# A change to a kernel

A Trainium2 kernel in Tile. Each change is traced through the code before it is run; then its result is given, and at the end why.

## The inputs

The reference program's inputs, by name, type and shape:

~~~text
x: float32 [4, 64, 64, 128]
L0_conv_cv1_w: float32 [64, 64]
L0_conv_cv1_g: float32 [64]
L0_conv_cv1_b: float32 [64]
L0_conv_in_proj_w: float32 [256, 64]
L0_conv_dw_w: float32 [3, 3, 1, 128]
L0_conv_dw_b: float32 [128]
L0_conv_x_proj_w: float32 [4, 36, 128]
L0_conv_dt_w: float32 [4, 128, 4]
L0_conv_dt_b: float32 [4, 128]
L0_conv_A_logs: float32 [512, 16]
L0_conv_Ds: float32 [512]
L0_conv_ln_g: float32 [128]
L0_conv_ln_b: float32 [128]
L0_conv_out_proj_w: float32 [64, 128]
L0_conv_cv2_w: float32 [64, 64]
L0_conv_cv2_g: float32 [64]
L0_conv_cv2_b: float32 [64]
L0_conv_bn0_g: float32 [64]
L0_conv_bn0_b: float32 [64]
L0_conv_c1_w: float32 [3, 3, 64, 64]
L0_conv_c1_b: float32 [64]
L0_conv_bn1_g: float32 [64]
L0_conv_bn1_b: float32 [64]
L0_conv_c2_w: float32 [3, 3, 64, 64]
L0_conv_c2_b: float32 [64]
L0_conv_bn2_g: float32 [64]
L0_conv_bn2_b: float32 [64]
L0_conv_c3_w: float32 [64, 64]
L0_conv_c3_b: float32 [64]
L0_conv_cv_w: float32 [64, 64]
L0_conv_cv_g: float32 [64]
L0_conv_cv_b: float32 [64]
L0_conv_cv3_w: float32 [128, 128]
L0_conv_cv3_g: float32 [128]
L0_conv_cv3_b: float32 [128]
L1_conv_ln1_w: float32 [128]
L1_conv_ln1_b: float32 [128]
L1_conv_in_proj_w: float32 [128, 512]
L1_conv_conv_w: float32 [256, 1, 3, 3]
L1_conv_conv_b: float32 [256]
L1_conv_x_proj_w: float32 [4, 40, 256]
L1_conv_dt_w: float32 [4, 256, 8]
L1_conv_dt_b: float32 [4, 256]
L1_conv_A_log: float32 [1024, 16]
L1_conv_Ds: float32 [1024]
L1_conv_onorm_w: float32 [256]
L1_conv_onorm_b: float32 [256]
L1_conv_out_proj_w: float32 [256, 128]
L1_conv_ln2_w: float32 [128]
L1_conv_ln2_b: float32 [128]
L1_conv_fc1_w: float32 [128, 512]
L1_conv_fc1_b: float32 [512]
L1_conv_fc2_w: float32 [512, 128]
L1_conv_fc2_b: float32 [128]
L2_conv_ln1_w: float32 [128]
L2_conv_ln1_b: float32 [128]
L2_conv_ln2_w: float32 [128]
L2_conv_ln2_b: float32 [128]
L2_conv_rel_pos: float32 [9, 8]
L2_conv_d_w1: float32 [392, 128]
L2_conv_d_b1: float32 [128]
L2_conv_d_w2: float32 [128, 1]
L2_conv_d_b2: float32 [1]
L2_conv_r_w1: float32 [392, 128]
L2_conv_r_b1: float32 [128]
L2_conv_r_w2: float32 [128, 1]
L2_conv_r_b2: float32 [1]
L2_conv_v_w: float32 [128, 128]
L2_conv_v_b: float32 [128]
L2_conv_o_w: float32 [128, 128]
L2_conv_o_b: float32 [128]
L2_conv_eml_gamma: float32 [1]
L2_conv_eml_lam: float32 [1]
L2_conv_eml_bias: float32 [1]
L3_conv_qkv_w: float32 [128, 384]
L3_conv_qkv_b: float32 [384]
L3_conv_proj_w: float32 [128, 128]
L3_conv_proj_b: float32 [128]
L3_conv_rpb: float32 [4, 13, 13]
L3_conv_g1_w: float32 [128, 64]
L3_conv_g1_b: float32 [64]
L3_conv_g2_w: float32 [64, 1]
L3_conv_g2_b: float32 [1]
~~~

## The kernel

This version passes the check below. Parts that the changes do not touch are left out, as marked.

~~~python
from contextlib import ExitStack
import numpy as np
import concourse.bass as bass
import concourse.tile as tile
from concourse import mybir
from concourse.masks import make_identity
F32 = mybir.dt.float32
BF16 = mybir.dt.bfloat16
AF = mybir.ActivationFunctionType
ALU = mybir.AluOpType
AX = mybir.AxisListType
PSUM = bass.MemoryType.PSUM
DRAM = bass.MemoryType.DRAM
P = 128
H = 64
HW = 64
L = HW * HW
T = 512
NCH = L // T
ROWS = T // HW
NS = 16
ND = 4
NG = 16
TS = 1024
HALVES = TS // T
NSTEP = L // TS
EPS = 1e-5
NEG = -1e30
RANKS = (4, 8)
TILES = (1, 2)
def image(t):
    return t.rearrange("p (r w) -> p r w", w=HW)
def chunk(c):
    return slice(c * T, (c + 1) * T)
# ... lines 35 to 42 stand in the diff
            nc.sync.dma_start(out=spread, in_=d_spread)
            nc.vector.tensor_copy(self.spread, spread)
        self.ident = pool.tile([P, P], F32, name="ident")
# ... lines 46 to 59 stand in the diff
    def __init__(self, engine, plan, kind):
        self.engine, self.plan, self.kind = engine, plan, kind
    def __getattr__(self, name):
        call = getattr(self.engine, name)
        kind = self.kind
        def counted(*args, **kw):
            out = kw.get("out", args[0] if args else None)
            if kind == "PE":
# ... lines 68 to 72 left out
                    us += 1.3
            else:
                us = (1.0e-3 if name.startswith("tensor_scalar") else 2.3e-3) * columns(out)
            self.plan.enter(kind, us)
            return call(*args, **kw)
        return counted
def columns(t):
    return int(np.prod(t.shape[1:]))
# ... lines 81 to 89 stand in the diff
        self.at = dict(PE=0.0, ACT=0.0, POOL=0.0)
        self.now, self.done = 0.0, 0.0
        self.posted, self.running = [], False
        self.tensor = Counted(nc.tensor, self, "PE")
        self.scalar = Counted(nc.scalar, self, "ACT")
        self.gpsimd = Counted(nc.gpsimd, self, "POOL")
        self.vector, self.sync = nc.vector, nc.sync
    def enter(self, kind, us):
        self.done = self.at[kind] = max(self.at[kind], self.done) + us
    def start(self):
        self.at = dict(PE=0.0, ACT=0.0, POOL=0.0)
# ... lines 101 to 106 left out
    def flush(self, *chains):
        posted, self.posted, held = self.posted, [], set()
        for chain, due, issue in posted:
            if chain in chains or due <= self.now and chain not in held:
                issue()
            else:
                held.add(chain)
                self.posted.append((chain, due, issue))
    def slot(self, u, sums):
        at = self.at
        self.now = u * UNIT
        self.flush()
        at["PE"] = max(at["PE"], self.now) + 1.1
        at["ACT"] = max(at["ACT"], at["PE"]) + 1.1
        at["POOL"] = max(at["POOL"], self.now - 1.2) + 2.4
        at["PE"] += sums
class Lane:
    def __init__(self, plan, gen):
        self.plan, self.gen = plan, gen
        self.next, self.ready, self.count = "", 0.0, 0
    def fits(self, more=0.0):
        plan = self.plan
        for what in self.next.split():
            if what == "SP":
                return self.ready <= plan.now
            kind = "ACT" if what == "TAB" else what
            start = max(plan.at[kind], self.ready)
            if start + USUAL[what] > plan.now + UNIT + SLACK[kind] + more:
                return False
        return True
    def step(self):
        plan = self.plan
        plan.done = max(self.ready, plan.now)
        try:
            self.next = next(self.gen)
        except StopIteration:
            return False
        self.ready = plan.done
        self.count += 1
        if isinstance(self.next, tuple):
            self.next, landed = self.next
            self.ready = max(self.ready, landed)
        return True
class ScanWeights:
    def __init__(self, tc, pool, layer, d_xp, d_dtw, d_av):
# ... lines 152 to 162 stand in the diff
        self.a = av[:, 0:n]
        nc.scalar.activation(self.a, self.a, AF.Exp)
        nc.vector.tensor_scalar_mul(self.a, self.a, -1.0)
        self.dtb = av[:, n : n + ND * nct].rearrange("p (k t) -> p k t", k=ND)
# ... lines 167 to 176 stand in the diff
        ]
NU = ND * NSTEP * NG
AHEAD = 22
class Scans:
    def __init__(self, tc, C, pool, psum, dram, tasks, plan):
        self.tc, self.nc, self.C, self.plan = tc, tc.nc, C, plan
        self.pool, self.psum, self.dram, self.tasks = pool, psum, dram, tasks
        self.live, self.later = {}, []
# ... lines 185 to 188 left out
    def view(t, k, c, part, parts):
        n = TS // parts
        at = c * TS + part * n
        if k % 2 == 0:
            return image(t[:, at : at + n])
        return t.rearrange("p (h w) -> p w h", w=HW)[:, at // HW : (at + n) // HW, :]
    def tile(self, name, bufs, tag=None, shape=(P, TS), dtype=F32):
        return self.pool.tile(list(shape), dtype, name=name, tag=tag or name, bufs=bufs)
    def bank(self):
        return self.psum.tile([P, T], F32, name="mp", tag="mp", bufs=1)
    def fetch(self, t):
# ... lines 200 to 205 stand in the diff
                cols = slice(c * TS, (c + 1) * TS)
                self.nc.sync.dma_start(out=xc[:, cols], in_=t.xcd[i][:, cols])
                yield
    def prepare(self, t, step):
        nc, W, half, post = self.plan, t.W, self.half, self.plan.post
        begin = self.plan.now
        k, c = t.steps[step]
        R = W.rank
        rows = R + 2 * NS
        xd = self.tile("xd", 1, shape=(P, T))
        if t.first is None:
            xdd = t.xdd[step] = self.dram.tile(
                [rows, TS], F32, name="xdd", tag=f"xdd{W.layer}", bufs=(4, 2 * len(t.steps))[W.layer]
            )
            ps = self.bank()
            for ti in range(W.nct):
                for i in range(HALVES):
                    nc.tensor.matmul(
                        image(ps[i * H : (i + 1) * H, :]),
                        W.xp[:, ti, k, :],
                        self.view(t.xc[ti], k, c, i, HALVES),
# ... lines 227 to 233 stand in the diff
                    nc.sync.dma_start(out=xdd[:, half(i)], in_=xd[i * H : i * H + rows, :])
            post("prep", store_xd)
            ready = max(self.plan.done, self.plan.now) + LANDING
            yield "PE"
        else:
            xdd, ready = t.first.xdd[step], begin
            for i in range(HALVES):
                nc.sync.dma_start(out=xd[i * H : i * H + R, :], in_=xdd[0:R, half(i)])
            yield "PE", self.plan.now + LANDING
        out = t.prepared[step] = {}
# ... lines 244 to 249 left out
        bias = W.dtb[:, k, t.ct : t.ct + 1]
        delta, low = self.tile("delta", 1), self.tile("low", 1)
        for i in range(HALVES):
            ps = self.bank()
            nc.tensor.matmul(
                ps,
                W.dtw[i * H : i * H + R, k, t.ct * P : (t.ct + 1) * P],
                xd[i * H : i * H + R, :],
# ... lines 258 to 261 left out
            nc.scalar.activation(low[:, half(i)], ps, AF.Abs, bias=bias)
            nc.scalar.activation(delta[:, half(i)], ps, AF.Relu, bias=bias)
            yield "PE" if i + 1 < HALVES else "ACT"
        nc.scalar.activation(low, low, AF.Exp, scale=-1.0)
        yield "ACT"
        nc.scalar.activation(low, low, AF.Ln, bias=1.0)
        yield "POOL"
        nc.gpsimd.tensor_add(delta, delta, low)
        yield "ACT POOL"
        parts = self.tile("parts", 1, shape=(P, 3, TS), dtype=BF16)
# ... lines 272 to 277 stand in the diff
        yield "ACT"
        nc.scalar.copy(parts[:, 1, :], delta)
        yield "POOL"
        nc.gpsimd.tensor_sub(parts[:, 2, :], delta, parts[:, 1, :])
        def own(part, j):
            if j == part == 0:
                out["delta"] = self.tile("dp", 2, shape=(96, 4, TS), dtype=BF16)
            nc.sync.dma_start(
                out=out["delta"][32 * part : 32 * part + 32, j, :], in_=parts[32 * j : 32 * j + 32, part, :]
            )
        for i in range(12):
            j, part = divmod(i, 3)
            post("rep", lambda part=part, j=j: own(part, j), begin + (9 + 0.7 * i) * UNIT)
        yield ""
    def unit(self, u):
        n, i = divmod(u, NU)
        step, g = divmod(i, NG)
        jj, j = divmod(g, 4)
        t = self.tasks[n]
# ... lines 297 to 304 stand in the diff
        t, step, jj, j, g = self.unit(u)
        dbu = self.live["dbu", u] = self.tile("dbu", 3)
        self.nc.gpsimd.tensor_mul(dbu, self.live.pop(("dub", u)), t.prepared[step]["B"])
    def decay(self, u):
        t, step, jj, j, g = self.unit(u)
        dp = t.prepared[step]["delta"]
        da = self.live["da", u] = self.psum.tile([P, TS], F32, name="da", tag="da", bufs=2)
        for i in range(HALVES):
            cols = self.half(i)
            self.nc.tensor.matmul(da[:, cols], self.C.spread[:, jj, :], dp[:, j, cols], start=True, stop=True)
        at = (t.steps[step][0] * t.W.nct + t.ct) * NG + g
        self.nc.scalar.activation(da, da, AF.Exp, scale=t.W.a[:, at : at + 1])
    def scan(self, u):
        nc = self.nc
        t, step, jj, j, g = self.unit(u)
        back = t.steps[step][0] >= 2
        way = slice(None, None, -1) if back else slice(None)
        if g == 0:
            t.states[step] = self.tile("state", 2, shape=(P, NG))
        da, dbu = self.live.pop(("da", u)), self.live.pop(("dbu", u))
        nc.vector.tensor_tensor_scan(
# ... lines 326 to 328 left out
            0.0 if step % NSTEP == 0 else t.states[step - 1][:, g : g + 1],
# ... lines 330 to 332 left out
        if step % NSTEP < NSTEP - 1:
            end = 0 if back else TS - 1
            nc.vector.tensor_copy(t.states[step][:, g : g + 1], da[:, end : end + 1])
        hc = self.live["hc", u] = self.tile("hc", 6)
        nc.vector.tensor_mul(hc, da, t.prepared[step]["C"])
    def sum_so_far(self, u, i):
        t, step, jj, j, g = self.unit(u)
        k, c = t.steps[step]
        if i == 0:
            self.live["yps"] = self.psum.tile([P, TS], F32, name="yps", tag="yps", bufs=1)
        if k == 0:
            if step == 0 and i == 0:
                t.skip = self.tile("skip", 1, shape=(P, P))
                self.nc.vector.tensor_scalar_mul(t.skip, self.C.ident, t.W.dsum[:, t.ct : t.ct + 1])
            lhs, rhs = t.skip, t.xc[t.ct]
        else:
            lhs, rhs = self.C.ident, t.y
        out = image(self.live["yps"][:, self.half(i)])
        self.nc.tensor.matmul(out, lhs, self.view(rhs, k, c, i, HALVES), start=True, stop=False)
    def add_up(self, u, i):
        for v in range(u - 3, u + 1):
            t, step, jj, j, g = self.unit(v)
# ... lines 355 to 361 stand in the diff
            )
            if i == HALVES - 1:
                del self.live["hc", v]
    def keep(self, u):
        nc = self.nc
        t, step, jj, j, g = self.unit(u)
        if g != NG - 1:
            return
        k, c = t.steps[step]
        if step == 0:
            t.y = self.pool.tile([P, L], F32, name="y", tag="y", bufs=1)
        nc.scalar.copy(self.view(t.y, k, c, 0, 1), image(self.live.pop("yps")))
        if step == len(t.steps) - 1:
            for c in range(NSTEP):
                cols = slice(c * TS, (c + 1) * TS)
                self.later.append(lambda t=t, cols=cols: nc.sync.dma_start(out=t.yd[:, cols], in_=t.y[:, cols]))
# ... lines 378 to 390 stand in the diff
                self.keep(u - 2)
            if 0 <= u + 3 < total:
                self.times_b(u + 3)
            if 0 <= u + 2 < total:
                self.decay(u + 2)
            if u >= 0 and u % NG in (2, 3):
                self.sum_so_far(u, u % NG - 2)
            if u >= 0 and u % 4 == 3:
                self.add_up(u, 0)
            if u > 0 and u % 4 == 0:
                self.add_up(u - 1, 1)
            self.plan.slot(u, (1.6 if u % 4 in (0, 3) else 0.0) + (2.1 if u % NG in (2, 3) else 0.0))
            ahead, rest = divmod(u + AHEAD, NG)
            if rest == 0:
                while pieces.step():
                    pass
# ... lines 407 to 428 stand in the diff
            self.later.pop(0)()
class Side:
    def __init__(self, tc, C, pool, psum, dram, x_in, d0, d1, plan):
        self.tc, self.nc, self.C = tc, plan, C
        self.storing, self.free = set(), {}
        self.pool, self.psum, self.dram = pool, psum, dram
        nc = self.nc
        self.fold = self.tile("fold", shape=(P, 32))
        nc.vector.tensor_copy(self.fold, C.ident[:, 0:32])
        for i in range(1, 4):
            nc.vector.tensor_add(self.fold, self.fold, C.ident[:, 32 * i : 32 * i + 32])
# ... lines 440 to 455 left out
        for i in range(2):
            bias, g, b = (v[:, 4 + 3 * i + j : 5 + 3 * i + j] for j in range(3))
            nc.vector.scalar_tensor_tensor(self.cb[:, i : i + 1], bias, g, b, ALU.mult, ALU.add)
# ... lines 459 to 467 left out
        ps = self.bank()
# ... lines 469 to 474 left out
        ps = self.bank()
# ... lines 476 to 484 left out
        for b in range(nb):
            for layer in range(2):
                for ct in range(TILES[layer]):
                    key = layer, b, ct
                    self.xcd[key] = dram.tile([P, L], F32, name=f"xcd{layer}{b}{ct}")
                    self.yd[key] = dram.tile([P, L], F32, name=f"yd{layer}{b}{ct}")
                    self.xid[key] = dram.tile([P, L], F32, name=f"xid{layer}{b}{ct}")
                    self.szd[key] = dram.tile([P, L], F32, name=f"szd{layer}{b}{ct}")
            self.catd[b] = dram.tile([H, L], F32, name=f"catd{b}")
            self.ld[b] = [dram.tile([H, L], F32, name=f"ld{b}{i}") for i in range(2)]
    def tile(self, name, tag=None, shape=(P, T), bufs=1):
        if (tag or name) in self.storing:
            self.flush()
        return self.pool.tile(list(shape), F32, name=name, tag=tag or name, bufs=bufs)
    def bank(self):
        return self.psum.tile([P, T], F32, name="ms", tag="ms", bufs=1)
    def store(self, tag, out, in_):
        self.storing.add(tag)
        if self.nc.running:
            self.free[tag] = max(self.nc.done, self.nc.now) + LANDING
        self.nc.post("side", lambda: self.nc.sync.dma_start(out=out, in_=in_))
    def flush(self):
        self.nc.flush("side")
        self.storing.clear()
    def when(self, hint, tag):
        return hint, self.free.get(tag, 0.0)
    def weights(self, src):
        self.flush()
# ... lines 513 to 519 left out
    def fetch(self, name, src):
        t = self.tile(name, bufs=2)
        self.nc.sync.dma_start(out=t, in_=src)
        self.landed = self.nc.now + LANDING
        return t
# ... lines 525 to 527 left out
    def tap(self, ps, lhs, pad, row, dx, **kw):
        out, at = slice(max(1 - dx, 0), min(HW + 1 - dx, HW)), slice(max(dx - 1, 0), min(HW - 1 + dx, HW))
        self.nc.tensor.matmul(image(ps)[:, :, out], lhs, pad[:, row : row + ROWS, at], **kw)
    def rows(self, pad, part, src, first, count):
        nc = self.nc
        a, b = max(first, 0), min(first + count, HW)
        if a > first:
            nc.gpsimd.memset(pad[part, 0 : a - first, :], 0.0)
        if b < first + count:
            nc.gpsimd.memset(pad[part, b - first : count, :], 0.0)
        nc.sync.dma_start(out=pad[part, a - first : b - first, :], in_=image(src)[:, a:b, :])
    def halves(self, load):
        tiles = []
        def start(n):
            pad = self.tile("pad", shape=(P, HW // 2 + 2, HW), bufs=2)
            load(pad, n)
            tiles.append((pad, self.nc.now + ROWS_LANDING))
        start(0)
        return tiles, start
    def depthwise(self, w, bias, src, dst):
        nc, n = self.nc, 32
        yield "SP POOL"
        self.flush()
# ... lines 551 to 556 left out
        def load(pad, m):
            i, half = divmod(m, 2)
            for dy in range(3):
                self.rows(pad, slice(dy * n, (dy + 1) * n), src[i * n : (i + 1) * n], half * HW // 2 + dy - 1, HW // 2)
        tiles, start = self.halves(load)
        for m in range(8):
            i, half = divmod(m, 2)
# ... lines 564 to 576 left out
            self.act(o, ps, AF.Silu, bias=bias[:, i : i + 1])
            self.store("o", self.across(dst, i * n, n, 4 * half), o)
    def conv(self, w, src):
        lo, hi = slice(0, H), slice(H, P)
        yield "SP"
        self.flush()
        def load(pad, half):
            self.rows(pad, hi, src, half * HW // 2 - 1, HW // 2 + 2)
            self.rows(pad, lo, src, half * HW // 2, HW // 2)
        tiles, start = self.halves(load)
# ... lines 587 to 600 left out
    def centered(self, xs, i):
        C, ps = self.C, self.bank()
        if len(xs) == 1:
            self.nc.tensor.matmul(ps, C.cen128, xs[0], start=True, stop=True)
        else:
            for n, x in enumerate(xs):
                self.nc.tensor.matmul(ps, C.cen256 if n == i else C.neg256, x, start=n == 0, stop=n == 1)
        return ps
    def norm(self, xs, out, then):
        nc, C = self.nc, self.C
        ds, sqs = [], []
        for i in range(len(xs)):
            ps = self.centered(xs, i)
# ... lines 614 to 617 left out
            if len(xs) == 1:
                sq = self.tile("sq")
                nc.scalar.activation(sq, ps, AF.Square)
                sqs.append(sq)
            yield "ACT" if i + 1 == len(xs) > 1 else "PE"
        if len(xs) > 1:
            for x, d in zip(xs, ds):
                nc.scalar.activation(x, d, AF.Square)
                sqs.append(x)
            yield "PE"
# ... lines 628 to 638 stand in the diff
            nc.gpsimd.tensor_mul(d, d, rs)
            out.append(d)
            yield then if d is ds[-1] else "POOL"
    def pre0(self, b):
        nc = self.nc
        wt = self.weights(self.d0a[:, 0 : 3 * P])
        cv12, inp = wt[:, 0:P], wt[0:H, P : 3 * P]
        lo, hi = slice(0, H), slice(H, P)
        x = self.fetch("x", self.x0[b, :, chunk(0)])
        for c in range(NCH):
# ... lines 649 to 651 left out
            if c + 1 < NCH:
                x = self.fetch("x", self.x0[b, :, chunk(c + 1)])
            yield self.when("TAB", "d0")
            rl = self.tile("d0")
            self.act(rl, ps, AF.Silu, scale=self.cv12g, bias=self.cv12b)
            yield "PE POOL"
            l = self.tile("sq")
# ... lines 659 to 665 left out
            self.store("sq", self.ld[b][0][:, chunk(c)], l[hi])
# ... lines 667 to 674 left out
    def convs(self, b):
# ... lines 676 to 678 left out
        c3, cw = wt[:, 0:H], wt[:, H:].rearrange("p (n t c) -> p n t c", n=2, t=6)
        lo, hi = slice(0, H), slice(H, P)
        for i in range(2):
            for item in self.conv(cw[:, i], self.ld[b][i]):
# ... lines 683 to 687 left out
                nc.scalar.activation(l, ps, AF.Relu, scale=self.bn12g[i], bias=self.cb[:, i : i + 1])
                if i == 0:
                    self.store("d0", self.across(self.ld[b][1], 0, H, c), l)
# ... lines 691 to 698 left out
                nc.scalar.activation(o, ps, AF.Relu, bias=self.c3b)
                self.store("o", self.across(self.catd[b], 0, H, c), o)
                yield "PE"
    def post0(self, b):
        nc = self.nc
        lo, hi = slice(0, H), slice(H, P)
        wt = self.weights(self.d0b)
        cv, outp, cv3 = wt[lo, 0:H], wt[:, H : 2 * H], wt[:, P : 2 * P]
        y = self.fetch("x", self.yd[0, b, 0][:, chunk(0)])
        yield "PE", self.landed
        for c in range(NCH):
# ... lines 710 to 715 left out
            x = self.fetch("x", self.x0[b, :, chunk(c)])
            if c + 1 < NCH:
                y = self.fetch("x", self.yd[0, b, 0][:, chunk(c + 1)])
            (n,) = ns
            nc.scalar.activation(n, n, AF.Identity, scale=self.lng, bias=self.lnb)
# ... lines 721 to 726 left out
            r = self.tile("sq")
# ... lines 728 to 732 left out
            self.act(cat[hi], ps[hi, :], AF.Silu, scale=self.cvg[hi], bias=self.cvb[hi])
# ... lines 734 to 738 left out
            self.act(o, ps, AF.Silu, scale=self.cv3g, bias=self.cv3b)
# ... lines 740 to 743 left out
    def pre1(self, b):
        nc = self.nc
        inp = self.weights(self.w1a)
        x = self.fetch("x", self.x1[b, :, chunk(0)])
# ... lines 748 to 752 left out
        for c in range(NCH):
# ... lines 754 to 756 left out
            if c + 1 < NCH:
                x = self.fetch("x", self.x1[b, :, chunk(c + 1)])
            for m in range(2):
                ps = project(m, xn)
                yield self.when("ACT", "sq")
                xi = self.tile("sq")
                nc.scalar.activation(xi, ps, AF.Identity, bias=self.bias1[:, m : m + 1])
                self.store("sq", self.xid[1, b, m][:, chunk(c)], xi)
                yield "PE"
            for m in range(2, 4):
# ... lines 767 to 769 left out
                self.act(sz, ps, AF.Silu, bias=self.bias1[:, m : m + 1])
# ... lines 771 to 774 left out
    def post1(self, b, chunks=range(NCH), wt=None):
        nc = self.nc
        wt = self.weights(self.w1b) if wt is None else wt
# ... lines 778 to 789 left out
        for c in chunks:
            ns = []
            yield from self.norm(ys, ns, "ACT")
            x = self.fetch("x", self.x1[b, :, chunk(c)])
            for ct, n in enumerate(ns):
                nc.scalar.activation(n, n, AF.Identity, scale=self.onw[:, ct : ct + 1], bias=self.onb[:, ct : ct + 1])
# ... lines 796 to 811 left out
            for m in range(4):
# ... lines 813 to 815 left out
                nc.scalar.activation(hid[:, m, :], ps, AF.Identity, bias=self.bias1[:, 4 + m : 5 + m])
# ... lines 817 to 824 left out
            nc.scalar.activation(o, ps, AF.Identity, bias=self.fc2b)
            yield "POOL"
            nc.gpsimd.tensor_add(o, o, x2)
            if c != chunks[-1]:
                ys, szs = start(c + chunks.step)
            yield "PE", self.landed
            self.store("o", self.x2[b, :, chunk(c)], o)
class Aside(Side):
    def __init__(self, side, n, spans, bank):
        self.__dict__.update(side.__dict__)
# ... lines 835 to 839 left out
        names = ("d0", "d1", "sq", "x2", "o", "x", "x'")
        for i, name in enumerate(names):
            self.parts[name] = parts[n * len(names) + i]
    def tile(self, name, tag=None, shape=(P, T), bufs=1):
        tag = tag or name
        if tag == "big":
            return self.big
        if bufs == 2:
            self.turn += 1
            tag += "'" * (self.turn % 2)
        return self.parts[tag]
# ... lines 851 to 854 left out
def order(nb):
    scans = [(layer, b) for layer in range(2) for b in range(nb)]
    side = [("pre0", b, None, (0, b)) for b in range(1, nb)]
    for b in range(nb):
        side += [("convs", b, None, None), ("post0", b, (0, b), None), ("pre1", b, (0, b), (1, b))]
    side += [("post1", b, (1, b), None) for b in range(nb - 1)]
    at = {which: n for n, which in enumerate(scans)}
    side = [(name, b, at.get(after, -1), at.get(before, len(scans))) for name, b, after, before in side]
    return scans, side
def scan_layers(tc, C, nb, x_in, d0, s0, d1, s1, out):
    nc = tc.nc
    with ExitStack() as es:
        pool = es.enter_context(tc.tile_pool(name="scan", bufs=1))
        side_pool = es.enter_context(tc.tile_pool(name="side", bufs=1))
        psum = es.enter_context(tc.tile_pool(name="psum", bufs=1, space=PSUM))
        dram = es.enter_context(tc.tile_pool(name="dram", bufs=1, space=DRAM))
        Ws = [ScanWeights(tc, pool, i, *d) for i, d in enumerate((s0, s1))]
        plan = Plan(nc)
        side = Side(tc, C, side_pool, psum, dram, x_in, d0, d1, plan)
        side.x2 = out
        groups, work = order(nb)
        tasks, group = [], []
        for n, (layer, b) in enumerate(groups):
            first = None
            for ct in range(TILES[layer]):
                xcd = [side.xcd[layer, b, i] for i in range(TILES[layer])]
                t = Task(Ws[layer], b, ct, first, xcd, side.yd[layer, b, ct])
                first = first or t
# ... lines 883 to 889 stand in the diff
            nonlocal lane, current, credit
            u = n * NU + i
            done = group[n] - (1 if i >= 8 or n and group[n - 1] == group[n] else 2)
            left, rate = -(lane.count if lane else 0), 0.0
            for name, b, after, before in ([current] if lane else []) + work:
                left += PIECES[name]
                rate = max(rate, left / max(last[before] - 8 - u, 1))
            credit = min(max(credit, 0.0) + max(rate, PACE), 50.0)
            while lane or work:
                if not lane:
# ... lines 900 to 902 left out
                    lane = Lane(plan, getattr(side, current[0])(current[1]))
                late = last[current[3]] <= u or any(last[w[3]] <= u for w in work)
                if not late and (credit < 1.0 or not lane.fits(0.06 * credit)):
                    break
                if not lane.step():
                    lane = None
                credit -= 1.0
        with tc.manual_schedule():
            for _ in side.pre0(0):
# ... lines 912 to 914 left out
            plan.flush("side")
            plan.running = False
            spans = [pool.tile([P, L], F32, name=name, tag=name, bufs=1) for name in ("xc0", "xc1", "y")]
            wt = side.weights(side.w1b)
            lanes = [side] + [
                Aside(side, n, spans, bank)
# ... lines 921 to 923 left out
            while lanes:
                lanes = [lane for lane in lanes if next(lane, None) is not None]
NB = 9
PW = HW + 2
HR = HW // 2 + 2
class Edges:
    def __init__(self, tc, C, es, nb, x_in, x_out, d_w, d_rel, d_v):
        self.nc, self.C, self.x_in, self.x_out = tc.nc, C, x_in, x_out
        nc = self.nc
        wp = es.enter_context(tc.tile_pool(name="l2w", bufs=1))
        self.pool = es.enter_context(tc.tile_pool(name="l2k", bufs=1))
        self.psum = es.enter_context(tc.tile_pool(name="l2p", bufs=1, space=PSUM))
        self.dram = es.enter_context(tc.tile_pool(name="l2d", bufs=1, space=DRAM))
# ... lines 937 to 967 left out
        ps = self.bank()
# ... lines 969 to 978 left out
        ps = self.bank()
# ... lines 980 to 983 left out
        nc.vector.tensor_copy(fold, C.ident[:, 0:32])
        for j in range(1, 4):
            nc.vector.tensor_add(fold, fold, C.ident[:, 32 * j : 32 * j + 32])
# ... lines 987 to 998 left out
        nc.scalar.activation(self.gsp, self.gsp, AF.Ln, bias=1.0)
# ... lines 1000 to 1012 left out
    def tile(self, name, bufs=1, shape=(P, T)):
        return self.pool.tile(list(shape), F32, name=name, tag=name, bufs=bufs)
    def statistics(self, b, c):
        nc, C, at = self.nc, self.C, {}
        d = self.norm[b % 2][:, c, :]
        def load():
            at["x"] = self.tile("xs", 2)
            nc.sync.dma_start(out=at["x"], in_=self.x_in[b, :, chunk(c)])
        def center():
            ps = self.bank()
            nc.tensor.matmul(ps, C.cen128, at["x"], start=True, stop=True)
            nc.scalar.copy(d, ps)
        def square():
            at["sq"] = self.tile("sqs")
            nc.gpsimd.tensor_mul(at["sq"], d, d)
        def variance():
            self.variance(at["sq"], self.rstd[:, c, :])
        return [load, center, square, variance]
    def variance(self, sq, out):
        ps = self.bank()
        self.nc.tensor.matmul(ps, self.C.ones128, sq, start=True, stop=True)
        self.nc.scalar.copy(out, ps)
    def project(self, b, c):
        nc = self.nc
        n = self.norm[b % 2][:, c, :]
        s, r = divmod(c, 4)
        def scale():
# ... lines 1040 to 1046 left out
        return [scale] + [lambda i=i: part(i) for i in range(2)]
    def rows(self, pad, first, some, i):
        to = pad[:, first : first + some.shape[1], 1 : 1 + HW]
        self.nc.scalar.activation(to, some, AF.Identity, bias=self.inb[:, i : i + 1])
    def values(self, b, s):
        def part(c, rows, first):
# ... lines 1053 to 1056 left out
            self.rows(self.vals[s], first, image(ps), 2)
        pieces = [lambda r=r: part(4 * s + r, slice(0, ROWS), 1 + r * ROWS) for r in range(4)]
        edge = (4, slice(0, 1), HR - 1) if s == 0 else (3, slice(ROWS - 1, ROWS), 0)
        return pieces + [lambda: part(*edge)]
    def edge_row(self):
        for first, second in self.near:
            self.nc.scalar.copy(second[:, 0, :], first[:, HR - 2, :])
    def edges(self, b, s, side):
        nc = self.nc
        out, steps, gone = {}, 2 * NB, 0
# ... lines 1067 to 1078 left out
        for n in range(steps):
            m, t = divmod(n, NB)
# ... lines 1081 to 1088 left out
            dy, dx = divmod(t, 3)
            hids = []
            for pair in range(2):
# ... lines 1092 to 1098 left out
                nc.scalar.activation(hid, hid, AF.Gelu, bias=self.relb[:, m, t : t + 1])
# ... lines 1100 to 1103 left out
            while gone * steps < len(side) * (n + 1):
                side[gone]()
# ... lines 1106 to 1108 left out
    def gates(self, out, half, first, second):
# ... lines 1110 to 1112 left out
        def resistance():
# ... lines 1114 to 1121 left out
            nc.scalar.activation(e, e, AF.Ln, bias=1.0)
            self.roots(first)
# ... lines 1124 to 1133 left out
        def sigmoid():
            g = half["g"]
            table()
            nc.scalar.activation(g, g, AF.Exp, scale=-1.0)
# ... lines 1138 to 1158 left out
    def gather(self, b, s, half, alone=False):
# ... lines 1160 to 1163 left out
        def load(t):
            gd = half["gd"]
            spread[t] = self.tile("spread", 2, (P, 4, T))
            src = bass.AP(gd.tensor, gd.offset + t * T, [[0, P], [32 * T, 4], [1, T]])
            nc.sync.dma_start(out=spread[t], in_=src)
# ... lines 1169 to 1184 left out
    def outputs(self, b, s, half):
        nc, C = self.nc, self.C
        half["var"] = None
        def output(j):
            at = {}
            def load():
                at["x"] = self.tile("xo", 2)
                nc.sync.dma_start(out=at["x"], in_=self.x_in[b, :, chunk(4 * s + j)])
# ... lines 1193 to 1197 left out
            def square():
                at["sq"] = self.tile("sqo")
                nc.gpsimd.tensor_mul(at["sq"], half["acc"][:, j, :], half["acc"][:, j, :])
            def variance():
                if half["var"] is None:
                    half["var"] = self.tile("var", 1, (P, 4, T))
                self.variance(at["sq"], half["var"][:, j, :])
            return [load, center, square, variance]
        return staggered([output(j) for j in range(4)])
    def finish(self, b, s, half):
        nc = self.nc
        def scale(j):
            nc.gpsimd.tensor_mul(half["acc"][:, j, :], half["acc"][:, j, :], half["var"][:, j, :])
        def store(j):
            o = half["acc"][:, j, :]
            nc.scalar.activation(o, o, AF.Identity, scale=self.ln2w, bias=self.ln2b)
            nc.sync.dma_start(out=self.x_out[b, :, chunk(4 * s + j)], in_=o)
        return [lambda j=j, f=f: f(j) for j in range(4) for f in (scale, store)]
def staggered(chunks):
    pieces = [chunk[0] for chunk in chunks[:1]]
    for i, (_, center, square, _) in enumerate(chunks):
        pieces += [after[0] for after in chunks[i + 1 : i + 2]] + [center]
        pieces += [before[3] for before in chunks[max(i - 1, 0) : i]] + [square]
    return pieces + [chunk[3] for chunk in chunks[-1:]]
def first_ahead(chunks):
    pieces = [chunk[0] for chunk in chunks[:1]]
    for i, chunk in enumerate(chunks):
        pieces += [after[0] for after in chunks[i + 1 : i + 2]] + chunk[1:]
    return pieces
# ... lines 1227 to 1229 left out
def layer2(tc, C, nb, x_in, x_out, d_w, d_rel, d_v):
    with ExitStack() as es:
        E = Edges(tc, C, es, nb, x_in, x_out, d_w, d_rel, d_v)
        def run(pieces):
            for piece in pieces:
# ... lines 1235 to 1239 left out
        with tc.manual_schedule():
# ... lines 1241 to 1244 left out
            for b in range(nb):
                for s in range(2):
                    if s == 0:
                        early = project(b, [4]) + [E.edge_row]
                        ahead = merged(project(b, range(5, 8)), statistics(b + 1, range(5)))
                        second = E.rstd[:, 5:8, :]
                    else:
                        early = []
                        ahead = merged(project(b + 1, range(4)), statistics(b + 1, range(5, 8)))
                        second = E.rstd[:, 0:5, :]
                    ahead = merged(ahead, E.values(b, s))
                    if halves:
                        first = [halves[-3][2]["var"]] if len(halves) > 2 else []
                        second = [second] if s == 0 or b + 1 < nb else []
                        early = merged(E.gates(out, halves[-1][2], first, second), early)
                    if len(halves) > 2:
                        early = early + E.finish(*halves[-3])
                    if len(halves) > 1:
                        ahead = merged(E.outputs(*halves[-2]), ahead)
                    if halves:
                        ahead = merged(E.gather(*halves[-1]), ahead)
                    out = E.edges(b, s, early + ahead)
                    halves.append((b, s, {}))
            third, second, last = halves[-3:]
            gates = E.gates(out, last[2], [third[2]["var"]], [])
            run(merged(gates, E.finish(*third) + E.outputs(*second)))
            run(E.gather(*last, alone=True))
            E.roots([second[2]["var"]])
            run(E.finish(*second) + E.outputs(*last))
            E.roots([last[2]["var"]])
            run(E.finish(*last))
KS = 7
NQ = L // P
NKR = 8
CASES = (0, 1, 2, NQ - 2, NQ - 1)
def first_key_row(t):
    return min(max(2 * t - 3, 0), HW - NKR)
def window_masks():
    m = np.full((P, len(CASES), NKR * HW), NEG, np.float32)
# ... lines 1284 to 1290 left out
def layer3(tc, C, nb, x_in, y_out, d_w, d_v, d_b, d_rpb, d_mask):
    nc = tc.nc
    NH, HD = 4, 32
    with ExitStack() as es:
        dram = es.enter_context(tc.tile_pool(name="l3d", bufs=1, space=DRAM))
        wp = es.enter_context(tc.tile_pool(name="l3w", bufs=1))
        one = es.enter_context(tc.tile_pool(name="l3a", bufs=1))
        work = es.enter_context(tc.tile_pool(name="l3k", bufs=2))
        psum = es.enter_context(tc.tile_pool(name="l3p", bufs=2, space=PSUM))
# ... lines 1300 to 1319 left out
        bias = wp.tile([P, len(CASES), NH, NKR * HW], F32, name="bias")
        for i, t in enumerate(CASES):
            mask = work.tile([P, NKR * HW], F32, name="mask", tag="mask")
            nc.sync.dma_start(out=mask, in_=d_mask[:, i, :])
            for h in range(NH):
                for r in range(2):
# ... lines 1326 to 1331 left out
                    nc.sync.dma_start(
                        out=bias[r * HW : (r + 1) * HW, i, h, :].rearrange(
# ... lines 1334 to 1337 left out
                nc.vector.tensor_add(bias[:, i, h, :], bias[:, i, h, :], mask)
# ... lines 1339 to 1341 left out
        for b in range(nb):
# ... lines 1343 to 1346 left out
            for c in range(NCH):
# ... lines 1348 to 1357 left out
                nc.scalar.activation(g1[:, cols], ps[0:64, :], AF.Relu, bias=g1b)
# ... lines 1359 to 1372 left out
            nc.scalar.activation(gate, ps, AF.Exp, scale=-1.0, bias=ng2b)
            nc.vector.tensor_scalar_add(gate, gate, 1.0)
            nc.vector.reciprocal(gate, gate)
            for t in range(NQ):
# ... lines 1377 to 1381 left out
                else:
                    case, vals = CASES.index(t), ve[:, 0:4, :] if base == 0 else ve[:, 4:8, :]
# ... lines 1384 to 1388 left out
                total = work.tile([P, NH], F32, name="total", tag="total")
                st = work.tile([P, NH, 4, P], F32, name="st", tag="st", bufs=2)
                for pair in range(2):
                    two = slice(2 * pair, 2 * pair + 2)
                    s = work.tile([P, 2, T], F32, name="s", tag="s", bufs=3)
                    nc.vector.tensor_add(s, sps[:, two, :], bias[:, case, two, :])
                    nc.vector.tensor_reduce(nmax[:, two], s, AX.X, ALU.max, negate=True)
                    for i in range(2):
                        h = 2 * pair + i
                        nc.scalar.activation(
# ... lines 1399 to 1401 left out
                            bias=nmax[:, h : h + 1],
                            accum_out=total[:, h : h + 1],
                        )
                        tps = psum.tile([P, 4, P], F32, name="tps", tag="tps", bufs=2)
                        for j in range(4):
                            nc.tensor.transpose(tps[:, j, :], s[:, i, j * P : (j + 1) * P], C.ident)
# ... lines 1408 to 1415 left out
                nc.vector.reciprocal(total, total)
                wide_total = work.tile([P, NH, HD], F32, name="wide_total", tag="wide_total")
                nc.vector.tensor_copy(wide_total, total.unsqueeze(2).to_broadcast([P, NH, HD]))
                ps = psum.tile([P, 3, P], F32, name="ps", tag="ps", bufs=1)
                nc.tensor.transpose(ps[:, 0, :], wide_total.rearrange("p h d -> p (h d)"), C.ident)
                nc.tensor.transpose(ps[:, 1, :], x[:, toks], C.ident)
# ... lines 1422 to 1432 left out
def cols(*arrays):
    out = []
    for a in arrays:
        a = np.asarray(a)
        a = a.reshape(a.shape[0], -1)
        if a.shape[0] < P:
            a = np.concatenate([a, np.zeros((P - a.shape[0], a.shape[1]), a.dtype)])
        out.append(a)
    return np.ascontiguousarray(np.concatenate(out, 1))
def halves(a):
    a = np.asarray(a)
    return np.swapaxes(a.reshape(-1, P, *a.shape[1:]), 0, 1)
def scan_arrays(x_proj, dt_w, dt_b, a_log, d):
    nk, rows, di = x_proj.shape
    a = np.transpose(a_log.reshape(nk, di // 8, 8, NS), (3, 2, 0, 1)).reshape(P, nk * di // 8)
    return (
        np.ascontiguousarray(halves(np.transpose(np.pad(x_proj, ((0, 0), (0, H - rows), (0, 0))), (2, 0, 1)))),
        np.ascontiguousarray(np.transpose(dt_w, (2, 0, 1))),
        cols(a, np.swapaxes(halves(dt_b.T), 1, 2), halves(d.reshape(nk, di).T)),
    )
def selectors():
    gather = np.zeros((P, 4, 32), np.float32)
    for p in range(P):
# ... lines 1456 to 1461 stand in the diff
def folded_taps(a):
    return np.transpose(a.reshape(4, 32, 3, 3), (2, 1, 0, 3)).reshape(96, 12)
def pack1(p):
    return (
        cols(p["in_proj_w"]),
        cols(halves(p["out_proj_w"]), p["fc1_w"], halves(p["fc2_w"])),
        cols(
# ... lines 1469 to 1475 left out
def pack0(p):
    def low(a):
        return np.concatenate([np.zeros_like(a), a])
    def shuffled(a):
        return np.swapaxes(a.reshape(2, 64, *a.shape[1:]), 0, 1).reshape(a.shape)
    cv12 = np.zeros((P, P), np.float32)
    cv12[H:, :H] = p["cv1_w"].T
    cv12[:H, H:] = p["cv2_w"].T
    def paired(a):
        w = np.transpose(a.reshape(3, 3, H, H), (0, 2, 1, 3))
        return np.concatenate([both(w[1], w[0]), low(w[2])], 1)
    def both(one, two):
        return np.concatenate([one, two])
# ... lines 1489 to 1501 left out
def pack2(p):
    def everywhere(a):
        return np.broadcast_to(a.reshape(1, 1), (P, 1))
    return dict(
# ... lines 1506 to 1508 left out
        rel=np.ascontiguousarray(
            np.concatenate([p["d_w1"][384:], p["r_w1"][384:], p["rel_pos"].T], 1)
# ... lines 1511 to 1517 left out
def pack3(p):
    return dict(
        w=cols(p["qkv_w"], p["proj_w"], p["g1_w"]),
        v=cols(
            p["qkv_b"][0:P], p["qkv_b"][P : 2 * P], np.broadcast_to(p["g2_b"].reshape(1, 1), (P, 1)),
            p["g1_b"], p["g2_w"],
        ),
        b=np.ascontiguousarray(
            np.broadcast_to(np.stack([p["qkv_b"][2 * P :], p["proj_b"]]), (P, 2, P))
# ... lines 1527 to 1530 left out
def layers(tc, nb, x_in, y_out, units, d0, s0, d1, s1, d2, d3):
    with ExitStack() as es:
        const = es.enter_context(tc.tile_pool(name="const", bufs=1))
        dram = es.enter_context(tc.tile_pool(name="between", bufs=1, space=DRAM))
        C = Consts(tc, const, *units)
# ... lines 1536 to 1540 left out
def kernel(**inputs):
    import concourse.bacc as bacc
    from concourse.bass_utils import run_bass_kernel_spmd
    inputs = {name: np.asarray(a) for name, a in inputs.items()}
# ... lines 1545 to 1548 left out
    def load(name, a):
        name = f"in_{name}_dram"
        arrays[name] = np.ascontiguousarray(a)
        return nc.dram_tensor(name, a.shape, mybir.dt.from_np(a.dtype), kind="ExternalInput").ap()
# ... lines 1553 to 1555 left out
    x_in = load("x", np.transpose(x.reshape(nb, L, P), (0, 2, 1)))
# ... lines 1557 to 1566 left out
    weights = [[load(f"w{i}_{j}", a) for j, a in enumerate(group)] for i, group in enumerate(weights)]
# ... lines 1568 to 1572 left out
~~~

## The check

Each version is built for the chip and then run in the instruction-level simulator with its race detector on. The run must end, and the outputs must be finite and agree with the reference within bounds. A version can fail by a data race, a semaphore race, a deadlock, NaN or inf, wrong values, a read of memory that it has not written, or a refusal by the build. The simulator fills memory that was never written with NaN and refuses most reads of bytes that still belong to an earlier tile. Tile gives a tile its slot at its first write; tiles of one tag take their slots in the order in which the code first writes them, while other ready work may be reordered; a deadlock over slots is found when the kernel is built.

## Change 1, to the kernel above

~~~diff
--- before.py
+++ after.py
@@ -35,8 +35,9 @@
 class Consts:
     def __init__(self, tc, pool, d_gather, d_spread):
         nc = tc.nc
-        self.gather = pool.tile([P, 4, 32], F32, name="gather")
-        nc.sync.dma_start(out=self.gather, in_=d_gather)
+        gather = pool.tile([P, 56], F32, name="gather")
+        nc.sync.dma_start(out=gather, in_=d_gather)
+        self.gather = [gather[:, 24 - 8 * jj : 56 - 8 * jj] for jj in range(4)]
         self.spread = pool.tile([96, 4, P], BF16, name="spread")
         with tc.tile_pool(name="spread32", bufs=1) as tmp:
             spread = tmp.tile([96, 4, P], F32, name="spread32")
@@ -46,14 +47,12 @@
         make_identity(nc, self.ident)
         self.ones128 = pool.tile([P, P], F32, name="ones128")
         nc.vector.memset(self.ones128, 1.0 / 128.0)
-        self.ones256 = pool.tile([P, P], F32, name="ones256")
-        nc.vector.memset(self.ones256, 1.0 / 256.0)
         self.cen128 = pool.tile([P, P], F32, name="cen128")
         nc.vector.tensor_sub(self.cen128, self.ident, self.ones128)
         self.cen256 = pool.tile([P, P], F32, name="cen256")
-        nc.vector.tensor_sub(self.cen256, self.ident, self.ones256)
         self.neg256 = pool.tile([P, P], F32, name="neg256")
         nc.vector.memset(self.neg256, -1.0 / 256.0)
+        nc.vector.tensor_add(self.cen256, self.ident, self.neg256)
         self.eps = pool.tile([P, 1], F32, name="eps")
         nc.vector.memset(self.eps, EPS)
 class Counted:
@@ -81,9 +80,9 @@
 UNIT = 3.85
 USUAL = dict(PE=2.1, ACT=0.7, TAB=3.3, POOL=1.3)
 SLACK = dict(PE=1.2, ACT=2.2, POOL=3.0)
-LANDING = 6.0
+LANDING = 8.0
 FOUR_LANDING = 12.0
-ROWS_LANDING = 12.0
+ROWS_LANDING = 14.0
 class Plan:
     def __init__(self, nc):
         self.nc = nc
@@ -152,11 +151,7 @@
         nc = tc.nc
         self.layer, self.nct, self.rank = layer, TILES[layer], RANKS[layer]
         nct, rank = self.nct, self.rank
-        self.xp = pool.tile([P, nct, ND, H], F32, name=f"xp{layer}")
-        nc.sync.dma_start(out=self.xp, in_=d_xp)
-        self.dtw = pool.tile([H + rank, ND, nct * P], F32, name=f"dtw{layer}")
-        for i in range(HALVES):
-            nc.sync.dma_start(out=self.dtw[i * H : i * H + rank], in_=d_dtw)
+        self.nc, self.pool, self.d_xp, self.d_dtw = nc, pool, d_xp, d_dtw
         n = ND * nct * NG
         av = pool.tile([P, n + 2 * ND * nct], F32, name=f"av{layer}")
         nc.sync.dma_start(out=av, in_=d_av)
@@ -167,10 +162,20 @@
         ds = av[:, n + ND * nct :].rearrange("p (t k) -> p t k", t=nct)
         self.dsum = pool.tile([P, nct], F32, name=f"dsum{layer}")
         nc.vector.reduce_sum(self.dsum, ds, axis=AX.X)
+    def load(self):
+        nct, most = self.nct, max(TILES)
+        tile = self.pool.tile([P, most * ND * (H + P)], F32, name="xpdt", tag="xpdt", bufs=1)
+        self.xp = tile[:, 0 : nct * ND * H].rearrange("p (t k h) -> p t k h", t=nct, k=ND)
+        at = most * ND * H
+        self.dtw = tile[:, at : at + ND * nct * P].rearrange("p (k c) -> p k c", k=ND)
+        self.nc.sync.dma_start(out=self.xp, in_=self.d_xp)
+        for i in range(HALVES):
+            self.nc.sync.dma_start(out=self.dtw[i * H : i * H + self.rank], in_=self.d_dtw)
 class Task:
     def __init__(self, W, b, ct, first, xcd, yd):
         self.W, self.b, self.ct, self.xcd, self.yd = W, b, ct, xcd, yd
         self.first = first
+        self.x_done = False
         self.xc, self.xdd, self.prepared, self.states, self.y = [], {}, {}, {}, None
         self.steps = [
             (k, c) for k in range(ND) for c in (reversed(range(NSTEP)) if k >= 2 else range(NSTEP))
@@ -200,6 +205,7 @@
         if t.first:
             t.xc = t.first.xc
             return
+        self.plan.flush("side")
         t.xc = [self.pool.tile([P, L], F32, name=f"xc{i}", tag=f"xc{i}", bufs=1) for i in range(t.W.nct)]
         for c in range(NSTEP):
             for i, xc in enumerate(t.xc):
@@ -227,7 +233,7 @@
                         start=ti == 0,
                         stop=ti == W.nct - 1,
                     )
-            yield "ACT"
+                yield "PE" if ti + 1 < W.nct else "ACT"
             nc.scalar.copy(xd, ps)
             def store_xd():
                 for i in range(HALVES):
@@ -272,6 +278,7 @@
         nc.scalar.copy(parts[:, 0, :], delta)
         nc.gpsimd.tensor_mul(image(low), image(delta), self.view(t.xc[t.ct], k, c, 0, 1))
         yield "POOL"
+        t.x_done = step == len(t.steps) - 1
         dud = out["du"] = self.dram.tile([P, TS], F32, name="dud", tag="dud", bufs=3)
         post("prep", lambda: nc.sync.dma_start(out=dud, in_=low))
         nc.gpsimd.tensor_sub(delta, delta, parts[:, 0, :])
@@ -297,8 +304,10 @@
         return t, step, jj, j, 4 * j + jj
     def load(self, u):
         t, step, jj, j, g = self.unit(u)
+        if g == 0:
+            self.plan.flush("prep")
         dud = t.prepared[step]["du"]
-        dub = self.live["dub", u] = self.tile("dub", 4)
+        dub = self.live["dub", u] = self.tile("dub", 5)
         src = bass.AP(dud.tensor, dud.offset + 8 * g * TS, [[0, NS], [TS, 8], [1, TS]])
         self.nc.sync.dma_start(out=dub, in_=src)
     def times_b(self, u):
@@ -355,7 +364,7 @@
             cols = self.half(i)
             self.nc.tensor.matmul(
                 self.live["yps"][32 * j : 32 * j + 32, cols],
-                self.C.gather[:, jj, :],
+                self.C.gather[jj],
                 self.live["hc", v][:, cols],
                 start=False,
                 stop=jj == 3,
@@ -378,13 +387,14 @@
     def run(self, between):
         total = NU * len(self.tasks)
         first = self.tasks[0]
+        first.W.load()
         for _ in self.fetch(first):
             pass
         for _ in self.prepare(first, 0):
             pass
         self.plan.start()
-        pieces, fetch = Lane(self.plan, iter(())), iter(())
-        for u in range(-6, total):
+        pieces, fetch, fetched = Lane(self.plan, iter(())), iter(()), 0
+        for u in range(-7, total):
             if u >= 0:
                 self.scan(u)
             if u >= 2:
@@ -407,22 +417,26 @@
                 self.plan.flush("prep", "rep")
             if rest == 0 and 0 < ahead < total // NG:
                 n, step = divmod(ahead, NU // NG)
-                if step == 0:
-                    self.plan.flush("side")
-                    fetch = self.fetch(self.tasks[n])
+                if step == 0 and self.tasks[n].W is not self.tasks[n - 1].W:
+                    self.tasks[n].W.load()
+                if step == 0 and fetched < n:
+                    fetch, fetched = self.fetch(self.tasks[n]), n
                     for _ in range(self.tasks[n].W.nct):
                         next(fetch, None)
                 pieces = Lane(self.plan, self.prepare(self.tasks[n], step))
+            n, step = divmod(ahead + 1, NU // NG)
+            if step == 0 and fetched < n < len(self.tasks) and self.tasks[n - 1].x_done:
+                fetch, fetched = self.fetch(self.tasks[n]), n
             next(fetch, None)
-            while (pieces.count < rest - 2 or pieces.fits()) and pieces.step():
+            while (pieces.count < rest - 1 or pieces.fits()) and pieces.step():
                 pass
             if u >= 0:
                 n, i = divmod(u, NU)
                 if self.later:
                     self.later.pop(0)()
                 between(n, i)
-            if 0 <= u + 6 < total:
-                self.load(u + 6)
+            if 0 <= u + 7 < total:
+                self.load(u + 7)
         self.add_up(total - 1, 1)
         self.keep(total - 1)
         while self.later:
@@ -628,11 +642,11 @@
         ps = self.bank()
         for i, sq in enumerate(sqs):
             nc.tensor.matmul(
-                ps, C.ones128 if len(xs) == 1 else C.ones256, sq, start=i == 0, stop=i == len(xs) - 1
+                ps, C.ones128, sq, start=i == 0, stop=i == len(xs) - 1
             )
         yield "ACT"
         rs = sqs[0]
-        nc.scalar.activation(rs, ps, AF.Ln, bias=C.eps)
+        nc.scalar.activation(rs, ps, AF.Ln, bias=C.eps, scale=1.0 / len(xs))
         nc.scalar.activation(rs, rs, AF.Exp, scale=-0.5)
         yield "POOL"
         for d in ds:
@@ -883,7 +897,7 @@
                 tasks.append(t)
                 group.append(n)
         scans = Scans(tc, C, pool, psum, dram, tasks, plan)
-        last = {g: group.index(g) * NU - AHEAD - 1 for g in range(1, len(groups))}
+        last = {g: group.index(g) * NU - AHEAD - NG - 1 for g in range(1, len(groups))}
         last[len(groups)] = NU * len(tasks) - 16
         lane, current, credit = None, None, 0.0
         def between(n, i):
@@ -1456,6 +1470,7 @@
         for jj in range(4):
             gather[p, jj, 8 * jj + p % 8] = 1.0
     spread = np.tile(np.transpose(gather, (2, 1, 0)), (3, 1, 1))
+    gather = np.concatenate([gather[:, 3, :], np.zeros((P, 24), np.float32)], 1)
     return gather, np.ascontiguousarray(spread)
 def folded_bias(a):
     return np.tile(a.reshape(4, 32).T, (4, 1))
~~~

### Trace

1. Hunks in order.
- `Consts`: `gather` becomes [128,56] with four windows; `ones256` goes; `cen256` is now ident + `neg256`.
- `LANDING` and `ROWS_LANDING` grow.
- `ScanWeights`: two tiles per layer become one tag `xpdt`, bufs=1, filled by `load()`.
- `Task.x_done` is added.
- `fetch` flushes "side".
- `prepare` yields after each `ti`, and sets `x_done` after the multiply that reads `xc`.
- `load(u)` flushes "prep" at g == 0; `dub` goes from 4 to 5 bufs.
- `add_up` uses `gather[jj]`.
- `run`: weight loads, early fetch, start at u = -7, loads seven ahead, forced count `rest - 1`.
- `norm`: `ones128` with `scale=1.0/len(xs)`.
- `last` is 16 units earlier; host `gather` is reshaped.

2. Gather window. Host: `gather[:, 3, :]` has its one at column 24 + p%8, then 24 zeros, width 56. Window jj starts at 24 - 8·jj, so the one sits locally at 8·jj + p%8, as in the old table. jj=0 spans 24:56 and jj=3 spans 0:32, all inside 56. `spread` is computed before `gather` is rebound, so it is unchanged. The output is still 32 partitions.

3. Constants and norm. `memset(self.neg256, -1.0 / 256.0)` now precedes the `tensor_add` that reads it, and ident - 1/256 is the same matrix. With two tiles, `ones128` gives twice the mean square; `scale=0.5` is applied to the input before `bias=C.eps`, since an ACTIVATE computes func(scale·in + bias) per the Trainium skill's ScalarE page. Result: ln(var + eps), as before. With one tile the scale is 1.

4. Weight tile shapes. Width is 2·4·(64+128) = 1536 floats. `xp` takes at most 2·4·64 = 512; `dtw` starts at 512 and takes at most 4·2·128 = 1024, ending at 1536. The views are [128,nct,4,64] and [128,4,nct·128], matching `d_xp` from `scan_arrays` and `d_dtw` of [rank,4,nct·128]. The `dtw` matmul reads only partitions `i * H : i * H + R`, which both DMAs fill.

5. Is `xpdt` overwritten while layer 0 still needs it? The reload stands at rest == 0, step == 0, after `while pieces.step(): pass` has ended the previous task's last `prepare`. `xp` and `dtw` are read only in the printed parts of `prepare`; `decay` uses `t.W.a` and the bias uses `W.dtb`, both in `av`. All old readers precede the new tile's first write, so the slot can be released. `first.W.load()` precedes the first `prepare`.

6. Open accumulation across the new yield. Between ti=0 and ti=1 other matmuls may issue, but during the scans `mp` is used by `prepare` alone and other work has its own tiles (`ms`, `da`, `yps`). Two live tiles do not share a bank. The two halves i write partitions 0-63 and 64-127, different quadrants, so one `start` does not clear the other half's bits (the zero region on the Trainium skill's PSUM page). The ACT copy comes after both ti.

7. Does `load` now run before `out["du"]` exists? Step 1 of task 0: `prepare` starts at u=-6 (ahead 1, rest 0). `load(16)` runs at u=9, where rest = 31 mod 16 = 15, one slot before the forced finish at u=10. The loop before it forces count ≥ 14. Yields before `du`, with nct=2: 2 + 1 for projection, at most 4 in the delta halves (lines 258 to 261 are left out), and 4 more (ACT, POOL, ACT POOL, POOL): 11. `du` is set on step 12, or 13 if lines 244 to 249 hold one yield. Fourteen covers both.

8. Is the `dud` store issued before `load` reads it? It is posted on "prep", and `if g == 0: self.plan.flush("prep")` issues it ahead of the DMA. At u=-7, `load(0)` follows the complete `prepare(first, 0)` and the same flush. Any posted B/C loads would move at most from u=10 to u=9; step 0's B and C readers run past both, so the needed two slots existed already.

9. `dub` slots. At slot u, `times_b(u+3)` pops first, then `load(u+7)` writes. Live are u+4 to u+7, four, with a fifth slot for the one being multiplied. `load(u+7)` reuses the slot of u+2, whose multiply was issued one slot earlier. No wait cycle.

10. Early fetch overwriting `xc`. Readers of `xc`: the projection, `tensor_mul(image(low)...)`, and `sum_so_far` for k == 0. `x_done` is set on the last step after the multiply; k == 0 covers steps 0 to 3, long scanned by then. A task with `first` only copies the list, and task n+1's fetch needs `tasks[n].x_done`, so a shared `xc` is protected.

11. Is enough fetched before step 0 projects? Latest early start: `x_done` on step 13, reached at rest 14, fetch taken at rest 15 with one DMA. At rest 0 `fetched == n` skips the nct loop, but `next(fetch, None)` before the pieces loop gives the second DMA, so c0 of both tiles is written first. Later trips add one per slot. If `x_done` comes after the rest-15 test, `fetched < n` takes the old path.

12. Is the source `xcd` written by then? Early fetch can start at ahead = 16n-1, so u ≥ 256n-38. The new `last` is 256n-39, and `between` forces the work when `last[...] <= u`, at the end of slot 256n-39. `fetch` then flushes "side". With two images, layer 1 work becomes available around u=264 and is due at 473. Lines 900 to 902 are left out.

13. Space during the scans. `xpdt` 6144 B replaces 1024+2048+2048+4096 = 9216; `gather` saves 288, `ones256` 512, `dub` adds 4096. Net +224 B per partition. The whole total cannot be formed.

14. Forecast. No fault was found. The riskiest access is the load of `du` one slot before the forced finish, closed by `pieces.count < rest - 1` with the "prep" flush; next is the early `xc` overwrite, closed by `x_done`. The remaining doubt is the 224 B and the left-out lines. The version is expected to pass.

Verdict before the run: it passes the check (chance of passing: 83 in 100).

### Result

The version passed the check. It also gave the right result on a Trainium2 chip.

## Why change 1 passed

A near version produced NaN or inf:

~~~text
NonfiniteError: dud_756 has 131072 nan elements, 100%
~~~

From that version to this one:

~~~diff
--- before.py
+++ after.py
@@ -305,4 +305,6 @@
     def load(self, u):
         t, step, jj, j, g = self.unit(u)
+        if g == 0:
+            self.plan.flush("prep")
         dud = t.prepared[step]["du"]
         dub = self.live["dub", u] = self.tile("dub", 5)
@@ -427,5 +429,5 @@
                 fetch, fetched = self.fetch(self.tasks[n]), n
             next(fetch, None)
-            while (pieces.count < rest - 2 or pieces.fits()) and pieces.step():
+            while (pieces.count < rest - 1 or pieces.fits()) and pieces.step():
                 pass
             if u >= 0:
~~~

The weakest place is `self.load(u + 7)`. It now reaches a new step's `g == 0` at u = 9, 25, ..., where `rest` is 15. The full `self.plan.flush("prep", "rep")` comes only at `rest == 0`, one slot later. With `load(u + 6)` the same load ran at u = 10, after that flush.

`prepare` binds `out["du"]` at once but only posts the store: `post("prep", lambda: nc.sync.dma_start(out=dud, in_=low))`. So `t.prepared[step]["du"]` can exist while no store has been issued. By the code, dependencies follow the order in which instructions are written, so a load written first has nothing to wait for. In this version `if g == 0: self.plan.flush("prep")` writes the store before the load.

The near version lacked that flush, and its message says `dud_756` was NaN in 131072 elements, 100% of what was read: the tile was not yet stored when it was read. The lookup did not fail, so `du` was already bound. Which step the tile belongs to, and why its store was still pending, are not shown; a due time later than the current slot, or a post made after that slot's own flush, would each leave it pending.

The other line, `rest - 1`, forces 14 generator steps rather than 13 at that slot. Alone it issues no posted store, though it can bring the post forward by a slot; either line without the other is not run.

The trace in hindsight. Step 8 decided it: it names the posted store and the flush that puts it ahead of the load, which is what the near version lacked. Step 7 covers only the binding of `du`.

The recounts hold: `rest` 15 at u = 9, `du` on step 12, `xpdt` 1536 floats, `last` at 256n-39, net +224 B.

Step 7's bounds on yields and step 8's remark on B and C lean on left-out lines; step 12 also assumes two images. The pass settles space and slot doubts for the tested build, and the chip run gave the right result.

To carry over. When a load is moved a slot earlier and its producer's store is only posted to a deferred list, check which flush issues that store before the load is written; the tile's being bound in a dictionary does not show it.
